# A change to a kernel

A Trainium2 kernel in raw Bass. Each change is traced through the code before it is run; then its result is given, and at the end why.

## The inputs

The reference program's inputs, by name, type and shape:

~~~text
dense_ctx: float32 [512, 16]
ids: int32 [512, 39]
tbl_0: float32 [125000, 16]
tbl_1: float32 [125000, 16]
tbl_2: float32 [1250, 16]
tbl_3: float32 [1250, 16]
tbl_4: float32 [12500, 16]
tbl_5: float32 [1000, 16]
tbl_6: float32 [1250, 16]
tbl_7: float32 [125000, 16]
tbl_8: float32 [1000, 16]
tbl_9: float32 [1000, 16]
tbl_10: float32 [1000, 16]
tbl_11: float32 [1250, 16]
tbl_12: float32 [1250, 16]
tbl_13: float32 [1250, 16]
tbl_14: float32 [1250, 16]
tbl_15: float32 [1250, 16]
tbl_16: float32 [12500, 16]
tbl_17: float32 [1000, 16]
tbl_18: float32 [12500, 16]
tbl_19: float32 [1000, 16]
tbl_20: float32 [1250, 16]
tbl_21: float32 [125000, 16]
tbl_22: float32 [125000, 16]
tbl_23: float32 [125000, 16]
tbl_24: float32 [1250, 16]
tbl_25: float32 [125000, 16]
tbl_26: float32 [125000, 16]
tbl_27: float32 [1000, 16]
tbl_28: float32 [125000, 16]
tbl_29: float32 [12500, 16]
tbl_30: float32 [12500, 16]
tbl_31: float32 [1000, 16]
tbl_32: float32 [1250, 16]
tbl_33: float32 [12500, 16]
tbl_34: float32 [12500, 16]
tbl_35: float32 [125000, 16]
tbl_36: float32 [1250, 16]
tbl_37: float32 [125000, 16]
tbl_38: float32 [1250, 16]
W_top1: float32 [400, 512]
b_top1: float32 [512]
W_top2: float32 [512, 256]
b_top2: float32 [256]
W_top3: float32 [256, 1]
L0_rec_W0: float32 [128, 1521]
L0_rec_b0: float32 [128]
L0_rec_W1: float32 [128, 4992]
L0_rec_b1: float32 [128]
L0_rec_W2: float32 [128, 4992]
L0_rec_b2: float32 [128]
~~~

## The kernel

This version passes the check below.

~~~python
from contextlib import ExitStack
import concourse.bass as bass
from concourse import mybir
F32 = mybir.dt.float32
F32R = mybir.dt.float32r
I32 = mybir.dt.int32
ALU = mybir.AluOpType
ACT = mybir.ActivationFunctionType
AX = mybir.AxisListType
P = 128
BATCH, FIELDS, DIM, HID = 512, 39, 16, 128
CTX = 16
TOP1, TOP2 = 512, 256
TILE_B = P // DIM
TILES = 4
GROUP_B = TILE_B * TILES
GROUP_N = P * TILES
GROUPS = BATCH // GROUP_B
NT = GROUPS * TILES
QUARTERS = P // GROUP_B
PER_Q = -(-FIELDS // QUARTERS)
SHORT_Q = FIELDS - PER_Q * (QUARTERS - 1)
COLS = QUARTERS * PER_Q
REPS, CHUNKS = 3, 7
ROWS = REPS * FIELDS
LAST_ROWS = 2 * FIELDS
HALF = (FIELDS - 1) // 2
BANK_F = 4
BANKS = -(-FIELDS // BANK_F)
LAST_F = FIELDS - BANK_F * (BANKS - 1)
RING = 5
GRAM = FIELDS + 1
ACT_SCALES = (1, 2, 4, 6, 7, 9)
DVE_SCALES = (0, 3, 5, 8)
POOL_SUMS = ((1, 2), (4,), (6,))
DVE_SUMS = ((0, 3), (5,), (7,), (8,))
N_ACT, N_DVE = len(ACT_SCALES), len(DVE_SCALES)
N_POOL_SUM, N_CHAIN, N_TAIL = len(POOL_SUMS), len(DVE_SUMS), 4
CHAIN_AT = {4: 0, 6: 1, 8: 2}
LAST_CHAIN_AT = 0
TAIL_AT = {1: 0, 3: 1, 5: 2, 7: 3}
GRAM_AT = 2
PAIR_SLOTS = ((0, 6), (0, 8), (1, 2), (1, 6), (2, 0), (2, 4), (2, 8))
LAYER0_SLOTS = ((1, 1), (1, 4), (1, 7), (2, 1), (2, 5), (2, 8), (3, 3))
HIGH_SLOT, LOW_SLOT, Z0_SLOT = (3, 4), (3, 5), (3, 8)
DIMS_SLOT, THREE_SLOT, TURN_SLOT, COPY_SLOT = (2, 1), (3, 1), (3, 5), (3, 7)
GATHERS_AT_ONCE = 2
EARLY = 4
def fields_of(m):
    return BANK_F if m < BANKS - 1 else LAST_F
def tower(nc, dense_ctx, ids, table, bases, W_top1, b_top1, W_top2, b_top2, W_top3,
          W0, b0, W1, b1, W2, b2, out):
    ctx = ExitStack()
    with ctx:
        def sb(name, shape, dt=F32):
            return ctx.enter_context(nc.sbuf_tensor(name, shape, dt))
        def pb(name):
            return ctx.enter_context(nc.psum_tensor(name, [P, 512], F32))
        def sem(name):
            return ctx.enter_context(nc.semaphore(name))
        ident = sb("ident", [P, P])
        mask = sb("mask", [P, TILE_B])
        ids_all = sb("ids_all", [P, GROUPS, PER_Q], I32)
        base = sb("base", [P, PER_Q], I32)
        idx = [sb(f"idx{u}", [P, PER_Q], I32) for u in range(2)]
        emb = [sb(f"emb{u}", [P, PER_Q, DIM]) for u in range(2)]
        embq = [sb(f"embq{u}", [P, DIM, PER_Q]) for u in range(2)]
        embt = [sb(f"embt{u}", [GROUP_B, DIM, COLS]) for u in range(2)]
        x0t = [sb(f"x0t{u}", [P, TILES, COLS]) for u in range(2)]
        x0a = sb("x0a", [P, TILES, COLS])
        x0t3 = sb("x0t3", [P, TILES, ROWS])
        x0r = sb("x0r", [ROWS, GROUP_N])
        late = sb("late", [P, CHUNKS * GROUP_N])
        x1h = [sb(f"x1h{u}", [P, GROUP_N], F32R) for u in range(2)]
        x1l = [sb(f"x1l{u}", [P, GROUP_N], F32R) for u in range(2)]
        w0t = sb("w0t", [ROWS, CHUNKS, HID])
        w1h = sb("w1h", [P, FIELDS * HID], F32R)
        w1l = sb("w1l", [P, FIELDS * HID], F32R)
        w2t = sb("w2t", [P, FIELDS, HID])
        prod = [sb(f"prod{m}", [P, BANK_F * HID]) for m in range(BANKS)]
        acc_d = [sb(f"acc_d{u}", [P, BANK_F * HID]) for u in range(2)]
        acc_p = [sb(f"acc_p{u}", [P, BANK_F * HID]) for u in range(2)]
        x2t = [sb(f"x2t{u}", [P, HID]) for u in range(2)]
        bdiag = [sb(f"bdiag{u}", [P, TILE_B, GRAM]) for u in range(2)]
        gram = sb("gram", [P, GRAM, BATCH])
        z0raw = sb("z0raw", [P, BATCH])
        b0c = sb("b0c", [P, 1])
        b2c = sb("b2c", [P, 1])
        b0s = sb("b0s", [P, 1])
        b2s = sb("b2s", [P, 1])
        wt3 = sb("wt3", [P, TOP2 // P])
        bt1 = sb("bt1", [P, TOP1 // P])
        bt2 = sb("bt2", [P, TOP2 // P])
        dctx = sb("dctx", [P, BATCH // P, CTX])
        yrow = x0r[0:1, :]
        flat = gram[:, :, :].rearrange("p c b -> p (c b)")
        w1raw = flat[:, 0:FIELDS * HID]
        w2raw = flat[:, 5120:5120 + FIELDS * HID]
        w0raw = flat[:, 10240:10240 + FIELDS * FIELDS]
        w0sym = flat[:, 12288:12288 + CHUNKS * ROWS]
        pairs = late[0:ROWS, :].rearrange("p (c n) -> p c n", c=CHUNKS)
        wt1 = late[:, 0:3 * TOP1].rearrange("p (c n) -> p c n", c=3)
        wt2 = late[:, 3 * TOP1:3 * TOP1 + TOP1 // P * TOP2].rearrange("p (c n) -> p c n", n=TOP2)
        wt1c = late[0:CTX, 5 * GROUP_N:6 * GROUP_N]
        dctxt = late[0:CTX, 6 * GROUP_N:7 * GROUP_N]
        z0s, z2s = prod[0], prod[1]
        h1 = [prod[2 + c] for c in range(TOP1 // P)]
        h2 = [prod[6 + c] for c in range(TOP2 // P)]
        x0d = nc.dram_tensor("x0_scratch", [2, 2 * FIELDS, GROUP_N], F32, kind="Internal").ap()
        yb = [pb(f"yb{i}") for i in range(RING)]
        p0 = pb("p0")
        pt = pb("pt")
        pg = pb("pg")
        ids_in = sem("ids_in")
        idx_ready = sem("idx_ready")
        gathered = [sem(f"gathered{u}") for u in range(2)]
        embq_ready = sem("embq_ready")
        embt_in = sem("embt_in")
        weights_in = sem("weights_in")
        w2_in = sem("w2_in")
        small_in = sem("small_in")
        b1_in = sem("b1_in")
        dense_in = sem("dense_in")
        consts = sem("consts")
        w0_sym = sem("w0_sym")
        w_turned = sem("w_turned")
        w_hi = sem("w_hi")
        w_lo = sem("w_lo")
        sp_waited = sem("sp_waited")
        x0a_in = sem("x0a_in")
        x0t_in = [sem(f"x0t_in{u}") for u in range(2)]
        x0t3_ready = sem("x0t3_ready")
        x0_turned = sem("x0_turned")
        x0r_ready = sem("x0r_ready")
        x0d_out = sem("x0d_out")
        rolled_in = [sem(f"rolled_in{h}") for h in range(2)]
        pairs_ready = sem("pairs_ready")
        l0_done = sem("l0_done")
        x1h_ready = sem("x1h_ready")
        x1l_ready = sem("x1l_ready")
        z0_ready = sem("z0_ready")
        bank_ready = sem("bank_ready")
        act_scaled = sem("act_scaled")
        dve_scaled = sem("dve_scaled")
        pool_summed = sem("pool_summed")
        chain_summed = sem("chain_summed")
        tail_summed = sem("tail_summed")
        bdiag_ready = sem("bdiag_ready")
        gram_done = sem("gram_done")
        gram_copied = sem("gram_copied")
        z2_done = sem("z2_done")
        z_ready = sem("z_ready")
        ctx_turned = sem("ctx_turned")
        bias_ready = sem("bias_ready")
        h1_done = sem("h1_done")
        h1_ready = sem("h1_ready")
        h2_done = sem("h2_done")
        h2_ready = sem("h2_ready")
        y_done = sem("y_done")
        y_ready = sem("y_ready")
        y_out = sem("y_out")
        def wait_scaled(eng, T, m):
            if m in ACT_SCALES:
                eng.wait_ge(act_scaled, T * N_ACT + ACT_SCALES.index(m) + 1)
            else:
                eng.wait_ge(dve_scaled, T * N_DVE + DVE_SCALES.index(m) + 1)
        def wait_product_free(eng, T, m):
            for k, ms in enumerate(POOL_SUMS):
                if m in ms:
                    eng.wait_ge(pool_summed, T * N_POOL_SUM + k + 1)
            for k, ms in enumerate(DVE_SUMS):
                if m in ms:
                    eng.wait_ge(chain_summed, T * N_CHAIN + k + 1)
            if m == BANKS - 1:
                eng.wait_ge(tail_summed, T * N_TAIL + 1)
        def at_least(T, n):
            return not isinstance(T, int) or T >= n
        W_BANKS = -(-FIELDS // 4)
        W0_BANKS = -(-CHUNKS // 4)
        TURNS = W0_BANKS + 2 * W_BANKS
        block = ctx.enter_context(nc.Block())
        @block.sync
        def _(sp):
            sp.dma_start(base[:, :], bases).then_inc(ids_in, 16)
            for h in range(QUARTERS):
                n = PER_Q if h < QUARTERS - 1 else SHORT_Q
                sp.dma_start(ids_all[h * GROUP_B:(h + 1) * GROUP_B, :, 0:n],
                             ids[:, h * PER_Q:h * PER_Q + n].rearrange("(g b) i -> b g i", b=GROUP_B)).then_inc(ids_in, 16)
            sp.dma_start(w0raw, W0).then_inc(weights_in, 16)
            sp.dma_start(w1raw, W1).then_inc(weights_in, 16)
            sp.dma_start(w2raw, W2).then_inc(w2_in, 16)
            sp.dma_start(dctx[:, :, :], dense_ctx.rearrange("(c p) n -> p c n", p=P)).then_inc(small_in, 16)
            with nc.allow_non_contiguous_dma(reason="a few bias columns"):
                sp.dma_start(wt3[:, :], W_top3.rearrange("(c p) n -> p (c n)", p=P)).then_inc(small_in, 16)
                sp.dma_start(bt1[:, :], b_top1.rearrange("(c p) -> p c", p=P)).then_inc(small_in, 16)
                sp.dma_start(bt2[:, :], b_top2.rearrange("(c p) -> p c", p=P)).then_inc(small_in, 16)
            def samples(g, u):
                for h in range(QUARTERS):
                    sp.dma_start(embt[u][:, :, h * PER_Q:(h + 1) * PER_Q],
                                 embq[u][h * GROUP_B:(h + 1) * GROUP_B, :, :]).then_inc(embt_in, 16)
            def columns(dst, g, u, done):
                for t in range(TILES):
                    sp.dma_start(dst[:, t, :], embt[u][t * TILE_B:(t + 1) * TILE_B, :, :]).then_inc(done, 16)
            def rolled(g, u):
                sp.wait_ge(x0r_ready, g + 1)
                sp.dma_start(x0d[u, :, :], x0r[0:2 * FIELDS, :]).then_inc(x0d_out, 16)
                sp.wait_ge(x0d_out, (g + 1) * 16)
                for h, (c0, c1) in enumerate(((0, EARLY), (EARLY, CHUNKS))):
                    for q in range(REPS):
                        n = c1 - c0 - (1 if q == REPS - 1 and c1 == CHUNKS else 0)
                        first = x0d[u, c0 + CHUNKS * q:c0 + CHUNKS * q + FIELDS, :]
                        row = first.ap[0][0]
                        src = bass.AP(first.tensor, first.offset, [[row, FIELDS], [row, n], [1, GROUP_N]])
                        sp.dma_start(pairs[q * FIELDS:(q + 1) * FIELDS, c0:c0 + n, :], src).then_inc(rolled_in[h], 16)
            def prepare(g, u):
                sp.wait_ge(embq_ready, g + 1)
                samples(g, u)
                if at_least(g, 1):
                    sp.wait_ge(x0t3_ready, g)
                    sp.sem_inc(sp_waited, 1)
                sp.wait_ge(embt_in, (g + 1) * (16 * QUARTERS))
                columns(x0a, g, u, x0a_in)
                rolled(g, u)
            def period(g, u, more=2):
                if more > 0:
                    if at_least(g, 1):
                        sp.wait_ge(act_scaled, g * (TILES * N_ACT))
                        sp.sem_inc(sp_waited, 1)
                        sp.wait_ge(dve_scaled, g * (TILES * N_DVE))
                        sp.wait_ge(bdiag_ready, g * (TILES * N_DVE))
                    columns(x0t[1 - u], g + 1, 1 - u, x0t_in[1 - u])
                if more > 1:
                    prepare(g + 2, u)
            prepare(0, 0)
            columns(x0t[0], 0, 0, x0t_in[0])
            prepare(1, 1)
            period(0, 0)
            period(1, 1)
            with sp.Fori(1, GROUPS // 2 - 1) as it:
                period(it * 2, 0)
                period(it * 2 + 1, 1)
            period(GROUPS - 2, 0, 1)
            sp.wait_ge(l0_done, GROUPS)
            sp.dma_start(wt1, W_top1[0:3 * P, :].rearrange("(c p) n -> p c n", p=P)).then_inc(dense_in, 16)
            sp.dma_start(wt1c, W_top1[3 * P:3 * P + CTX, :]).then_inc(dense_in, 16)
            sp.dma_start(wt2, W_top2.rearrange("(c p) n -> p c n", p=P)).then_inc(dense_in, 16)
            sp.wait_ge(y_ready, 1)
            sp.dma_start(out.rearrange("b n -> n b"), yrow).then_inc(y_out, 16)
            sp.wait_ge(y_out, 16)
        @block.gpsimd
        def _(pool):
            def rows_of(g, u):
                pool.tensor_tensor(idx[u][:, 0:SHORT_Q], ids_all[:, g, 0:SHORT_Q] if isinstance(g, int) else
                                   ids_all[:, bass.ds(g, 1), 0:SHORT_Q].rearrange("p g i -> p (g i)"),
                                   base[:, 0:SHORT_Q], ALU.add).then_inc(idx_ready, 1)
                n = (QUARTERS - 1) * GROUP_B
                pool.tensor_tensor(idx[u][0:n, SHORT_Q:PER_Q], ids_all[0:n, g, SHORT_Q:PER_Q] if isinstance(g, int) else
                                   ids_all[0:n, bass.ds(g, 1), SHORT_Q:PER_Q].rearrange("p g i -> p (g i)"),
                                   base[0:n, SHORT_Q:PER_Q], ALU.add).then_inc(idx_ready, 1)
            def gather(u, i):
                n = P if i < SHORT_Q else (QUARTERS - 1) * GROUP_B
                pool.indirect_dma_start(emb[u][0:n, i, :], None, table[:, :],
                                        bass.IndirectOffsetOnAxis(idx[u][0:n, i:i + 1], 0)).then_inc(gathered[u], 16)
            for u in range(2):
                pool.memset(emb[u][:, :, :], 0.0).then_inc(consts, 1)
            pool.wait_ge(consts, 2)
            pool.wait_ge(ids_in, 16 * (1 + QUARTERS))
            for u in range(2):
                rows_of(u, u)
                pool.wait_ge(idx_ready, 2 * (u + 1))
                for i in range(PER_Q):
                    gather(u, i)
            pool.memset(ident[:, :], 1.0).then_inc(consts, 1)
            pool.memset(mask[:, :], 1.0).then_inc(consts, 1)
            pool.wait_ge(consts, 3)
            pool.affine_select(out=ident[:, :], in_=ident[:, :], compare_op=ALU.is_equal, fill=0.0,
                               base=0, pattern=[[-1, P]], channel_multiplier=1).then_inc(consts, 1)
            pool.wait_ge(consts, 5)
            pool.affine_select(out=mask[:, :], in_=mask[:, :], compare_op=ALU.is_ge, fill=0.0,
                               base=0, pattern=[[-DIM, TILE_B]], channel_multiplier=1).then_inc(consts, 1)
            pool.wait_ge(consts, 6)
            pool.affine_select(out=mask[:, :], in_=mask[:, :], compare_op=ALU.is_ge, fill=0.0,
                               base=DIM - 1, pattern=[[DIM, TILE_B]], channel_multiplier=-1).then_inc(consts, 1)
            pool.wait_ge(consts, 7)
            for u in range(2):
                pool.tensor_copy(bdiag[u][:, :, FIELDS], mask[:, :]).then_inc(consts, 1)
            def tile(g, t, u):
                T = g * TILES + t
                if at_least(T, 2):
                    pool.wait_ge(gram_done, T - 1)
                pool.tensor_tensor(bdiag[t % 2][:, :, 0:FIELDS],
                                   mask[:, :, None].to_broadcast([P, TILE_B, FIELDS]),
                                   x0t[u][:, t, None, 0:FIELDS].to_broadcast([P, TILE_B, FIELDS]),
                                   ALU.mult).then_inc(bdiag_ready, N_DVE)
            def sums(g, t, k):
                T = g * TILES + t
                acc = acc_p[t % 2]
                for m in POOL_SUMS[k]:
                    wait_scaled(pool, T, m)
                if k == 0:
                    if at_least(T, 2):
                        pool.wait_ge(tail_summed, (T - 2) * N_TAIL + 2)
                    a, b = (prod[m][:, :] for m in POOL_SUMS[0])
                    pool.tensor_tensor(acc[:, :], a, b, ALU.add).then_inc(pool_summed, 1)
                else:
                    pool.wait_ge(pool_summed, T * N_POOL_SUM + k)
                    pool.tensor_tensor(acc[:, :], acc[:, :], prod[POOL_SUMS[k][0]][:, :],
                                       ALU.add).then_inc(pool_summed, 1)
            def period(g, u, more):
                pool.wait_ge(x0t_in[u], (g + 2 - u) * (8 * TILES))
                todo = list(range(PER_Q)) if more else []
                if more:
                    pool.wait_ge(embq_ready, g + 1)
                for t in range(TILES):
                    tile(g, t, u)
                    if more and t == 0:
                        rows_of(g + 2, u)
                    for s in range(N_POOL_SUM):
                        if more and t == 0 and s == 0:
                            pool.wait_ge(idx_ready, 2 * (g + 3))
                        sums(g, t, s)
                        for i in todo[:GATHERS_AT_ONCE]:
                            gather(u, i)
                        del todo[:GATHERS_AT_ONCE]
            period(0, 0, True)
            period(1, 1, True)
            with pool.Fori(1, GROUPS // 2 - 1) as it:
                period(it * 2, 0, True)
                period(it * 2 + 1, 1, True)
            period(GROUPS - 2, 0, False)
            period(GROUPS - 1, 1, False)
        @block.scalar
        def _(act):
            with nc.allow_non_contiguous_dma(reason="a few bias columns"):
                act.dma_start(b0c[:, :], b0.rearrange("(p n) -> p n", n=1)).then_inc(small_in, 16)
                act.dma_start(b2c[:, :], b2.rearrange("(p n) -> p n", n=1)).then_inc(small_in, 16)
            act.dma_start(prod[BANKS - 1][:, LAST_F * HID:BANK_F * HID],
                          b1.rearrange("(a h) -> a h", a=1).to_broadcast([P, HID])).then_inc(b1_in, 16)
            for n in range(W0_BANKS + W_BANKS):
                act.wait_ge(w_turned, n + 1)
                if n < W0_BANKS:
                    for i in range(4 * n, min(4 * n + 4, CHUNKS)):
                        rows = ROWS if i < CHUNKS - 1 else LAST_ROWS
                        op = act.activation(w0t[0:rows, i, :], yb[n % RING][0:rows, (i % 4) * HID:(i % 4 + 1) * HID], ACT.Copy)
                    op.then_inc(w_hi, 1)
                else:
                    j = 4 * (n - W0_BANKS)
                    w = min(4, FIELDS - j) * HID
                    act.activation(w1h[:, j * HID:j * HID + w], yb[n % RING][:, 0:w], ACT.Copy).then_inc(w_hi, 1)
            act.wait_ge(small_in, 16 * 6)
            act.activation(b0s[:, :], b0c[:, :], ACT.Copy, scale=float(DIM)).then_inc(bias_ready, 1)
            act.activation(b2s[:, :], b2c[:, :], ACT.Copy, scale=float(DIM)).then_inc(bias_ready, 1)
            def copy_fields(g):
                act.wait_ge(x0_turned, g + 1)
                if at_least(g, 1):
                    act.wait_ge(pairs_ready, g * CHUNKS)
                act.activation(x0r[:, :], pt[0:ROWS, :], ACT.Copy).then_inc(x0r_ready, 1)
            def dims_outside(g, half_g, u):
                act.wait_ge(gathered[u], (half_g + 1) * (16 * PER_Q))
                if at_least(g, 2):
                    act.wait_ge(embt_in, (g - 1) * (16 * QUARTERS))
                act.activation(embq[u][:, :, :], emb[u][:, :, :].rearrange("p i d -> p d i"),
                               ACT.Copy).then_inc(embq_ready, 1)
            def three_times(g):
                act.wait_ge(x0a_in, (g + 1) * (16 * TILES))
                if at_least(g, 1):
                    act.wait_ge(x0_turned, g)
                act.activation(x0t3[:, :, :].rearrange("p t (r j) -> p t r j", r=REPS),
                               x0a[:, :, None, 0:FIELDS].to_broadcast([P, TILES, REPS, FIELDS]),
                               ACT.Copy).then_inc(x0t3_ready, 1)
            def high_part(g, u):
                act.wait_ge(l0_done, g + 1)
                if at_least(g, 2):
                    act.wait_ge(bank_ready, (g - 1) * (TILES * BANKS))
                act.activation(x1h[u][:, :], p0[:, :], ACT.Identity, bias=b0c[:, :]).then_inc(x1h_ready, 1)
            def copy_gram(T):
                act.wait_ge(gram_done, T + 1)
                act.activation(gram[:, :, bass.ds(T * TILE_B, TILE_B)],
                               pg[:, 0:TILE_B * GRAM].rearrange("p (b c) -> p c b", c=GRAM),
                               ACT.Copy).then_inc(gram_copied, 1)
            def scale(g, t, u, m):
                T = g * TILES + t
                if t == 0 and m == ACT_SCALES[0]:
                    act.wait_ge(x0t_in[u], (g + 2 - u) * (8 * TILES))
                act.wait_ge(bank_ready, T * BANKS + m + 1)
                if at_least(T, 1):
                    wait_product_free(act, T - 1, m)
                for i in range(fields_of(m)):
                    j = BANK_F * m + i
                    op = act.activation(prod[m][:, i * HID:(i + 1) * HID], yb[m % RING][:, i * HID:(i + 1) * HID],
                                        ACT.Copy, scale=x0t[u][:, t, j:j + 1])
                op.then_inc(act_scaled, 1)
            def period(g, half_g, u, more):
                for t in range(TILES):
                    T = g * TILES + t
                    for m in range(BANKS):
                        if m in ACT_SCALES:
                            scale(g, t, u, m)
                        if more > 0 and (t, m) == HIGH_SLOT:
                            high_part(g + 1, 1 - u)
                        if more > 1 and (t, m) == DIMS_SLOT:
                            dims_outside(g + 2, half_g + 1, u)
                        if more > 1 and (t, m) == THREE_SLOT:
                            three_times(g + 2)
                        if more > 1 and (t, m) == COPY_SLOT:
                            copy_fields(g + 2)
                        if m == GRAM_AT and at_least(T, 2):
                            copy_gram(T - 2)
            dims_outside(0, 0, 0)
            three_times(0)
            copy_fields(0)
            dims_outside(1, 0, 1)
            three_times(1)
            high_part(0, 0)
            copy_fields(1)
            period(0, 0, 0, 2)
            period(1, 0, 1, 2)
            with act.Fori(1, GROUPS // 2 - 1) as it:
                period(it * 2, it, 0, 2)
                period(it * 2 + 1, it, 1, 2)
            period(GROUPS - 2, GROUPS // 2 - 1, 0, 1)
            period(GROUPS - 1, GROUPS // 2 - 1, 1, 0)
            copy_gram(NT - 2)
            copy_gram(NT - 1)
            act.wait_ge(ctx_turned, 1)
            act.activation(dctxt, pt[0:CTX, :], ACT.Copy).then_inc(z_ready, 1)
            act.wait_ge(z0_ready, GROUPS)
            act.wait_ge(pool_summed, NT * N_POOL_SUM)
            act.wait_ge(tail_summed, NT * N_TAIL)
            act.activation(z0s[:, :], z0raw[:, :], ACT.Identity, bias=b0s[:, :]).then_inc(z_ready, 1)
            act.wait_ge(z2_done, 1)
            act.activation(z2s[:, :], p0[:, :], ACT.Identity, bias=b2s[:, :]).then_inc(z_ready, 1)
            for c in range(TOP1 // P):
                act.wait_ge(h1_done, c + 1)
                act.activation(h1[c][:, :], yb[c][:, :], ACT.Relu, bias=bt1[:, c:c + 1]).then_inc(h1_ready, 1)
            for c in range(TOP2 // P):
                act.wait_ge(h2_done, c + 1)
                act.activation(h2[c][:, :], (pt, pg)[c][:, :], ACT.Relu, bias=bt2[:, c:c + 1]).then_inc(h2_ready, 1)
            act.wait_ge(y_done, 1)
            act.activation(yrow, p0[0:1, :], ACT.Copy).then_inc(y_ready, 1)
        @block.vector
        def _(dve):
            dve.wait_ge(weights_in, 32)
            step = FIELDS + 1
            def cut(at, n):
                return w0raw[:, at:at + step * (n - 1) + 1:step]
            for s in range(HALF + 1):
                at = (s % CHUNKS) * ROWS + (s // CHUNKS) * FIELDS
                n = FIELDS - s
                if s == 0:
                    dve.tensor_copy(w0sym[:, at:at + FIELDS], cut(0, FIELDS)).then_inc(w0_sym, 1)
                else:
                    dve.tensor_tensor(w0sym[:, at:at + n], cut(s, n), cut(FIELDS * s, n), ALU.add).then_inc(w0_sym, 1)
                    dve.tensor_tensor(w0sym[:, at + n:at + FIELDS], cut(step * n + s - FIELDS, s),
                                      cut(step * n + FIELDS * (s - FIELDS), s), ALU.add).then_inc(w0_sym, 1)
            for n in range(W0_BANKS, TURNS):
                k = n - W0_BANKS
                j = 4 * (k % W_BANKS)
                w = min(4, FIELDS - j) * HID
                dve.wait_ge(w_turned, n + 1)
                if k < W_BANKS:
                    dve.wait_ge(w_hi, n + 1)
                    dve.tensor_tensor(w1l[:, j * HID:j * HID + w], yb[n % RING][:, 0:w],
                                      w1h[:, j * HID:j * HID + w].bitcast(F32), ALU.subtract).then_inc(w_lo, 1)
                else:
                    dve.tensor_copy(w2t[:, j:j + w // HID, :].rearrange("p j h -> p (j h)"),
                                    yb[n % RING][:, 0:w]).then_inc(w_lo, 1)
            def pair_chunk(g, c):
                rows = ROWS if c < CHUNKS - 1 else LAST_ROWS
                if c == 0:
                    dve.wait_ge(x0r_ready, g + 1)
                if c in (0, EARLY):
                    dve.wait_ge(rolled_in[c // EARLY], (g + 1) * (16 * REPS))
                dve.tensor_tensor(pairs[0:rows, c, :], pairs[0:rows, c, :], x0r[0:rows, :],
                                  ALU.mult).then_inc(pairs_ready, 1)
            def low_part(g, u):
                dve.wait_ge(x1h_ready, g + 1)
                dve.scalar_tensor_tensor(out=x1l[u][:, :], in0=p0[:, :], scalar=b0c[:, :],
                                         in1=x1h[u][:, :].bitcast(F32), op0=ALU.add,
                                         op1=ALU.subtract).then_inc(x1l_ready, 1)
            def sum_dims(g):
                dve.wait_ge(l0_done, g + 1)
                dve.tensor_reduce(z0raw[:, bass.ds(g * GROUP_B, GROUP_B)],
                                  p0[:, :].rearrange("p (b d) -> p b d", d=DIM), AX.X,
                                  ALU.add).then_inc(z0_ready, 1)
            def scale(g, t, u, m):
                T = g * TILES + t
                n = fields_of(m)
                if t == 0 and m == DVE_SCALES[0]:
                    dve.wait_ge(x0t_in[u], (g + 2 - u) * (8 * TILES))
                dve.wait_ge(bank_ready, T * BANKS + m + 1)
                if at_least(T, 1):
                    wait_product_free(dve, T - 1, m)
                dve.tensor_tensor(prod[m][:, 0:n * HID].rearrange("p (j h) -> p j h", h=HID),
                                  yb[m % RING][:, 0:n * HID].rearrange("p (j h) -> p j h", h=HID),
                                  x0t[u][:, t, BANK_F * m:BANK_F * m + n, None].to_broadcast([P, n, HID]),
                                  ALU.mult).then_inc(dve_scaled, 1)
            def chain_sum(T, p, k):
                acc = acc_d[p]
                for m in DVE_SUMS[k]:
                    wait_scaled(dve, T, m)
                if k == 0:
                    if at_least(T, 2):
                        dve.wait_ge(tail_summed, (T - 1) * N_TAIL)
                    a, b = (prod[m][:, :] for m in DVE_SUMS[0])
                    dve.tensor_tensor(acc[:, :], a, b, ALU.add).then_inc(chain_summed, 1)
                else:
                    dve.wait_ge(chain_summed, T * N_CHAIN + k)
                    dve.tensor_tensor(acc[:, :], acc[:, :], prod[DVE_SUMS[k][0]][:, :],
                                      ALU.add).then_inc(chain_summed, 1)
            def tail_sum(T, p, k):
                acc = acc_d[p]
                if k == 0:
                    dve.wait_ge(chain_summed, (T + 1) * N_CHAIN)
                    wait_scaled(dve, T, BANKS - 1)
                    dve.tensor_tensor(acc[:, :], acc[:, :], prod[BANKS - 1][:, :], ALU.add).then_inc(tail_summed, 1)
                    return
                dve.wait_ge(tail_summed, T * N_TAIL + k)
                if k == 1:
                    dve.wait_ge(pool_summed, (T + 1) * N_POOL_SUM)
                    dve.tensor_tensor(acc[:, :], acc[:, :], acc_p[p][:, :], ALU.add).then_inc(tail_summed, 1)
                elif k == 2:
                    dve.tensor_tensor(acc[:, 0:2 * HID], acc[:, 0:2 * HID], acc[:, 2 * HID:4 * HID],
                                      ALU.add).then_inc(tail_summed, 1)
                else:
                    if at_least(T, 2):
                        dve.wait_ge(gram_done, T - 1)
                    dve.tensor_tensor(x2t[p][:, :], acc[:, 0:HID], acc[:, HID:2 * HID],
                                      ALU.add).then_inc(tail_summed, 1)
            def period(g, u, more):
                for t in range(TILES):
                    T = g * TILES + t
                    for m in range(BANKS):
                        if m in DVE_SCALES:
                            scale(g, t, u, m)
                        if m == LAST_CHAIN_AT and at_least(T, 1):
                            chain_sum(T - 1, (t + 1) % 2, N_CHAIN - 1)
                        if m in CHAIN_AT:
                            chain_sum(T, t % 2, CHAIN_AT[m])
                        if m in TAIL_AT and at_least(T, 1):
                            tail_sum(T - 1, (t + 1) % 2, TAIL_AT[m])
                        if more and (t, m) in PAIR_SLOTS:
                            pair_chunk(g + 1, PAIR_SLOTS.index((t, m)))
                        if more and (t, m) == LOW_SLOT:
                            low_part(g + 1, 1 - u)
                        if more and (t, m) == Z0_SLOT:
                            sum_dims(g + 1)
            for c in range(CHUNKS):
                pair_chunk(0, c)
            low_part(0, 0)
            sum_dims(0)
            dve.wait_ge(b1_in, 16)
            period(0, 0, True)
            period(1, 1, True)
            with dve.Fori(1, GROUPS // 2 - 1) as it:
                period(it * 2, 0, True)
                period(it * 2 + 1, 1, True)
            period(GROUPS - 2, 0, True)
            period(GROUPS - 1, 1, False)
            chain_sum(NT - 1, (NT - 1) % 2, N_CHAIN - 1)
            for k in range(N_TAIL):
                tail_sum(NT - 1, (NT - 1) % 2, k)
        @block.tensor
        def _(pe):
            pe.wait_ge(consts, 9)
            pe.wait_ge(w0_sym, 2 * HALF + 1)
            def wait_bank(n):
                if n < W0_BANKS + RING:
                    if n >= RING:
                        pe.wait_ge(w_hi, n - RING + 1)
                else:
                    pe.wait_ge(w_lo, n - RING - W0_BANKS + 1)
            for n in range(TURNS):
                if n >= RING:
                    wait_bank(n)
                if n == W0_BANKS + W_BANKS:
                    pe.wait_ge(w2_in, 16)
                if n < W0_BANKS:
                    for i in range(4 * n, min(4 * n + 4, CHUNKS)):
                        rows = ROWS if i < CHUNKS - 1 else LAST_ROWS
                        op = pe.transpose(yb[n % RING][0:rows, (i % 4) * HID:(i % 4 + 1) * HID],
                                          w0sym[:, i * ROWS:i * ROWS + rows], ident[:, :])
                else:
                    raw = w1raw if n < W0_BANKS + W_BANKS else w2raw
                    j0 = 4 * ((n - W0_BANKS) % W_BANKS)
                    for j in range(j0, min(j0 + 4, FIELDS)):
                        op = pe.transpose(yb[n % RING][:, (j - j0) * HID:(j - j0 + 1) * HID],
                                          raw[:, j * HID:(j + 1) * HID], ident[:, :])
                op.then_inc(w_turned, 1)
            def turn_fields(g):
                pe.wait_ge(x0t3_ready, g + 1)
                if at_least(g, 1):
                    pe.wait_ge(x0r_ready, g)
                for t in range(TILES):
                    op = pe.transpose(pt[0:ROWS, t * P:(t + 1) * P], x0t3[:, t, :], ident[:, :])
                op.then_inc(x0_turned, 1)
            def layer0(g, c):
                if c == 0 and at_least(g, 1):
                    pe.wait_ge(x1h_ready, g)
                    pe.wait_ge(x1l_ready, g)
                    pe.wait_ge(z0_ready, g)
                rows = ROWS if c < CHUNKS - 1 else LAST_ROWS
                pe.wait_ge(pairs_ready, g * CHUNKS + c + 1)
                op = pe.matmul(p0[:, :], w0t[0:rows, c, :], pairs[0:rows, c, :],
                               start=(c == 0), stop=(c == CHUNKS - 1))
                if c == CHUNKS - 1:
                    op.then_inc(l0_done, 1)
            def gram_product(T, p):
                pe.wait_ge(tail_summed, (T + 1) * N_TAIL)
                pe.wait_ge(bdiag_ready, (T + 1) * N_DVE)
                if at_least(T, 1):
                    pe.wait_ge(gram_copied, T)
                pe.matmul(pg[:, 0:TILE_B * GRAM], x2t[p][:, :],
                          bdiag[p][:, :, :].rearrange("p b c -> p (b c)"),
                          start=True, stop=True).then_inc(gram_done, 1)
            def layer1_bank(g, t, u, m):
                T = g * TILES + t
                if m >= RING:
                    wait_scaled(pe, T, m - RING)
                elif at_least(T, 1):
                    wait_scaled(pe, T - 1, m + BANKS - RING)
                w = fields_of(m) * HID
                at = BANK_F * m * HID
                cols = slice(t * P, (t + 1) * P)
                hi, lo = x1h[u][:, cols], x1l[u][:, cols]
                pe.matmul(yb[m % RING][:, 0:w], hi, w1h[:, at:at + w], start=True, stop=False)
                pe.matmul(yb[m % RING][:, 0:w], hi, w1l[:, at:at + w], start=False, stop=False)
                pe.matmul(yb[m % RING][:, 0:w], lo, w1h[:, at:at + w], start=False,
                          stop=True).then_inc(bank_ready, 1)
            def period(g, u, more):
                pe.wait_ge(x1h_ready, g + 1)
                pe.wait_ge(x1l_ready, g + 1)
                for t in range(TILES):
                    T = g * TILES + t
                    for m in range(BANKS):
                        layer1_bank(g, t, u, m)
                        if m == GRAM_AT and at_least(T, 2):
                            gram_product(T - 2, t % 2)
                        if (t, m) == TURN_SLOT and more > 1:
                            turn_fields(g + 2)
                        if (t, m) in LAYER0_SLOTS and more > 0:
                            layer0(g + 1, LAYER0_SLOTS.index((t, m)))
            turn_fields(0)
            pe.wait_ge(w_hi, W0_BANKS)
            for c in range(CHUNKS):
                layer0(0, c)
            turn_fields(1)
            pe.wait_ge(w_hi, W0_BANKS + W_BANKS)
            pe.wait_ge(w_lo, 2 * W_BANKS)
            period(0, 0, 2)
            period(1, 1, 2)
            with pe.Fori(1, GROUPS // 2 - 1) as it:
                period(it * 2, 0, 2)
                period(it * 2 + 1, 1, 2)
            period(GROUPS - 2, 0, 1)
            period(GROUPS - 1, 1, 0)
            pe.wait_ge(small_in, 16 * 6)
            pe.wait_ge(x0r_ready, GROUPS)
            for c in range(BATCH // P):
                op = pe.transpose(pt[0:CTX, c * P:(c + 1) * P], dctx[:, c, :], ident[:, :])
            op.then_inc(ctx_turned, 1)
            gram_product(NT - 2, 0)
            gram_product(NT - 1, 1)
            pe.wait_ge(gram_copied, NT)
            for j in range(FIELDS):
                op = pe.matmul(p0[:, :], w2t[:, j, :], gram[:, j, :], start=(j == 0), stop=(j == FIELDS - 1))
            op.then_inc(z2_done, 1)
            pe.wait_ge(z_ready, 2)
            pe.wait_ge(dense_in, 16 * 3)
            for c in range(TOP1 // P):
                wait_scaled(pe, NT - 1, BANKS - RING + c)
                cols = slice(c * P, (c + 1) * P)
                pe.matmul(yb[c][:, :], wt1[:, 0, cols], z0s[:, :], start=True, stop=False)
                pe.matmul(yb[c][:, :], wt1[:, 1, cols], gram[:, FIELDS, :], start=False, stop=False)
                pe.matmul(yb[c][:, :], wt1c[:, cols], dctxt, start=False, stop=False)
            pe.wait_ge(z_ready, 3)
            for c in range(TOP1 // P):
                pe.matmul(yb[c][:, :], wt1[:, 2, c * P:(c + 1) * P], z2s[:, :], start=False,
                          stop=True).then_inc(h1_done, 1)
            for c in range(TOP1 // P):
                pe.wait_ge(h1_ready, c + 1)
                for o in range(TOP2 // P):
                    op = pe.matmul((pt, pg)[o][:, :], wt2[:, c, o * P:(o + 1) * P], h1[c][:, :],
                                   start=(c == 0), stop=(c == TOP1 // P - 1))
                    if c == TOP1 // P - 1:
                        op.then_inc(h2_done, 1)
            for c in range(TOP2 // P):
                pe.wait_ge(h2_ready, c + 1)
                op = pe.matmul(p0[0:1, :], wt3[:, c:c + 1], h2[c][:, :], start=(c == 0), stop=(c == TOP2 // P - 1))
            op.then_inc(y_done, 1)
_REST = ["W_top1", "b_top1", "W_top2", "b_top2", "W_top3", "L0_rec_W0", "L0_rec_b0",
         "L0_rec_W1", "L0_rec_b1", "L0_rec_W2", "L0_rec_b2"]
def kernel(**inputs):
    import numpy as _np
    import concourse.bacc as _bacc
    from concourse import mybir as _mybir
    from concourse.bass_utils import run_bass_kernel_spmd as _run
    nc = _bacc.Bacc("TRN2", target_bir_lowering=False, num_devices=1,
                     dynamic_dma_scratch_size=8192)
    arrays, aps = {}, {}
    tables = [_np.asarray(inputs[f"tbl_{j}"]) for j in range(FIELDS)]
    begins = [0]
    for t in tables[:-1]:
        begins.append(begins[-1] + t.shape[0])
    begins += [0] * (COLS - FIELDS)
    laid = {"table": _np.concatenate(tables, axis=0),
            "bases": _np.repeat(_np.array(begins, _np.int32).reshape(QUARTERS, PER_Q), GROUP_B, axis=0)}
    for name in ["dense_ctx", "ids", "table", "bases"] + _REST:
        a = _np.ascontiguousarray(laid[name] if name in laid else inputs[name])
        arrays[f"in_{name}_dram"] = a
        aps[name] = nc.dram_tensor(f"in_{name}_dram", a.shape, _mybir.dt.from_np(a.dtype),
                                   kind="ExternalInput").ap()
    out = nc.dram_tensor("out_0_dram", (BATCH, 1), _mybir.dt.float32, kind="ExternalOutput").ap()
    tower(nc, aps["dense_ctx"], aps["ids"], aps["table"], aps["bases"], *[aps[n] for n in _REST], out)
    r = _run(nc, [arrays], core_ids=[0])
    return r.results[0]["out_0_dram"]
~~~

## The check

Each version is built for the chip and then run in the instruction-level simulator with its race detector on. The run must end, and the outputs must be finite and agree with the reference within bounds. A version can fail by a data race, a semaphore race, a deadlock, NaN or inf, wrong values, a read of memory that it has not written, or a refusal by the build. The simulator fills memory that was never written with NaN and refuses most reads of bytes that still belong to an earlier tile. The race detector takes semaphore waits and drains, with what follows from them, as order. Queue order serves between TensorE's matmuls and transposes, except in the row-tile case below; on another engine it does not order a compute instruction's write after an earlier compute instruction's read, whatever the distance. It also counts as data races, when nothing orders them, two engines on one PSUM bank and 32-partition quadrant, reads included; two matmuls from different row tiles of one tiling mode into one bank and quadrant; and two Pool instructions in which different Q7 cores both read or both write the same 16 partitions, the cores being counted from each operand's start partition. A wait on an engine's compute instruction covers its earlier compute instructions. Most reads of SBUF or PSUM bytes last written under another tensor's name are refused, padding included.

## Change 1, to the kernel above

~~~diff
--- before.py
+++ after.py
@@ -36,15 +36,16 @@
 DVE_SUMS = ((0, 3), (5,), (7,), (8,))
 N_ACT, N_DVE = len(ACT_SCALES), len(DVE_SCALES)
 N_POOL_SUM, N_CHAIN, N_TAIL = len(POOL_SUMS), len(DVE_SUMS), 4
-CHAIN_AT = {4: 0, 6: 1, 8: 2}
-LAST_CHAIN_AT = 0
-TAIL_AT = {1: 0, 3: 1, 5: 2, 7: 3}
-GRAM_AT = 2
-PAIR_SLOTS = ((0, 6), (0, 8), (1, 2), (1, 6), (2, 0), (2, 4), (2, 8))
-LAYER0_SLOTS = ((1, 1), (1, 4), (1, 7), (2, 1), (2, 5), (2, 8), (3, 3))
-HIGH_SLOT, LOW_SLOT, Z0_SLOT = (3, 4), (3, 5), (3, 8)
+SUMS_AT = {0: (("last chain", 3),),
+           3: (("tail", 0), ("chain", 0)),
+           5: (("tail", 1), ("chain", 1), ("tail", 2)),
+           8: (("chain", 2), ("tail", 3))}
+GRAM_AT = 4
+PAIR_SLOTS = ((0, 7), (1, 1), (1, 4), (1, 7), (2, 1), (2, 4), (2, 7))
+LAYER0_SLOTS = ((1, 3), (1, 6), (1, 9), (2, 2), (2, 6), (2, 9), (3, 2))
+HIGH_SLOT, LOW_SLOT, Z0_SLOT = (3, 3), (3, 6), (3, 9)
 DIMS_SLOT, THREE_SLOT, TURN_SLOT, COPY_SLOT = (2, 1), (3, 1), (3, 5), (3, 7)
-GATHERS_AT_ONCE = 2
+FIRST_GATHERS = 4
 EARLY = 4
 def fields_of(m):
     return BANK_F if m < BANKS - 1 else LAST_F
@@ -116,7 +117,8 @@
         gathered = [sem(f"gathered{u}") for u in range(2)]
         embq_ready = sem("embq_ready")
         embt_in = sem("embt_in")
-        weights_in = sem("weights_in")
+        w0_in = sem("w0_in")
+        w1_in = sem("w1_in")
         w2_in = sem("w2_in")
         small_in = sem("small_in")
         b1_in = sem("b1_in")
@@ -186,9 +188,8 @@
                 n = PER_Q if h < QUARTERS - 1 else SHORT_Q
                 sp.dma_start(ids_all[h * GROUP_B:(h + 1) * GROUP_B, :, 0:n],
                              ids[:, h * PER_Q:h * PER_Q + n].rearrange("(g b) i -> b g i", b=GROUP_B)).then_inc(ids_in, 16)
-            sp.dma_start(w0raw, W0).then_inc(weights_in, 16)
-            sp.dma_start(w1raw, W1).then_inc(weights_in, 16)
-            sp.dma_start(w2raw, W2).then_inc(w2_in, 16)
+            sp.dma_start(w0raw, W0).then_inc(w0_in, 16)
+            sp.dma_start(w1raw, W1).then_inc(w1_in, 16)
             sp.dma_start(dctx[:, :, :], dense_ctx.rearrange("(c p) n -> p c n", p=P)).then_inc(small_in, 16)
             with nc.allow_non_contiguous_dma(reason="a few bias columns"):
                 sp.dma_start(wt3[:, :], W_top3.rearrange("(c p) n -> p (c n)", p=P)).then_inc(small_in, 16)
@@ -232,6 +233,7 @@
                 if more > 1:
                     prepare(g + 2, u)
             prepare(0, 0)
+            sp.dma_start(w2raw, W2).then_inc(w2_in, 16)
             columns(x0t[0], 0, 0, x0t_in[0])
             prepare(1, 1)
             period(0, 0)
@@ -261,29 +263,29 @@
                 n = P if i < SHORT_Q else (QUARTERS - 1) * GROUP_B
                 pool.indirect_dma_start(emb[u][0:n, i, :], None, table[:, :],
                                         bass.IndirectOffsetOnAxis(idx[u][0:n, i:i + 1], 0)).then_inc(gathered[u], 16)
+            pool.memset(ident[:, :], 1.0).then_inc(consts, 1)
+            pool.memset(mask[:, :], 1.0).then_inc(consts, 1)
+            pool.wait_ge(consts, 1)
+            pool.affine_select(out=ident[:, :], in_=ident[:, :], compare_op=ALU.is_equal, fill=0.0,
+                               base=0, pattern=[[-1, P]], channel_multiplier=1).then_inc(consts, 1)
+            pool.wait_ge(consts, 3)
+            pool.affine_select(out=mask[:, :], in_=mask[:, :], compare_op=ALU.is_ge, fill=0.0,
+                               base=0, pattern=[[-DIM, TILE_B]], channel_multiplier=1).then_inc(consts, 1)
+            pool.wait_ge(consts, 4)
+            pool.affine_select(out=mask[:, :], in_=mask[:, :], compare_op=ALU.is_ge, fill=0.0,
+                               base=DIM - 1, pattern=[[DIM, TILE_B]], channel_multiplier=-1).then_inc(consts, 1)
+            pool.wait_ge(consts, 5)
+            for u in range(2):
+                pool.tensor_copy(bdiag[u][:, :, FIELDS], mask[:, :]).then_inc(consts, 1)
             for u in range(2):
                 pool.memset(emb[u][:, :, :], 0.0).then_inc(consts, 1)
-            pool.wait_ge(consts, 2)
+            pool.wait_ge(consts, 9)
             pool.wait_ge(ids_in, 16 * (1 + QUARTERS))
             for u in range(2):
                 rows_of(u, u)
                 pool.wait_ge(idx_ready, 2 * (u + 1))
                 for i in range(PER_Q):
                     gather(u, i)
-            pool.memset(ident[:, :], 1.0).then_inc(consts, 1)
-            pool.memset(mask[:, :], 1.0).then_inc(consts, 1)
-            pool.wait_ge(consts, 3)
-            pool.affine_select(out=ident[:, :], in_=ident[:, :], compare_op=ALU.is_equal, fill=0.0,
-                               base=0, pattern=[[-1, P]], channel_multiplier=1).then_inc(consts, 1)
-            pool.wait_ge(consts, 5)
-            pool.affine_select(out=mask[:, :], in_=mask[:, :], compare_op=ALU.is_ge, fill=0.0,
-                               base=0, pattern=[[-DIM, TILE_B]], channel_multiplier=1).then_inc(consts, 1)
-            pool.wait_ge(consts, 6)
-            pool.affine_select(out=mask[:, :], in_=mask[:, :], compare_op=ALU.is_ge, fill=0.0,
-                               base=DIM - 1, pattern=[[DIM, TILE_B]], channel_multiplier=-1).then_inc(consts, 1)
-            pool.wait_ge(consts, 7)
-            for u in range(2):
-                pool.tensor_copy(bdiag[u][:, :, FIELDS], mask[:, :]).then_inc(consts, 1)
             def tile(g, t, u):
                 T = g * TILES + t
                 if at_least(T, 2):
@@ -307,21 +309,20 @@
                     pool.tensor_tensor(acc[:, :], acc[:, :], prod[POOL_SUMS[k][0]][:, :],
                                        ALU.add).then_inc(pool_summed, 1)
             def period(g, u, more):
-                pool.wait_ge(x0t_in[u], (g + 2 - u) * (8 * TILES))
                 todo = list(range(PER_Q)) if more else []
                 if more:
-                    pool.wait_ge(embq_ready, g + 1)
+                    rows_of(g + 2, u)
+                    pool.wait_ge(idx_ready, 2 * (g + 3))
+                    pool.wait_ge(embq_ready, g + 2)
+                pool.wait_ge(x0t_in[u], (g + 2 - u) * (8 * TILES))
                 for t in range(TILES):
                     tile(g, t, u)
-                    if more and t == 0:
-                        rows_of(g + 2, u)
+                    for i in (todo[:FIRST_GATHERS] if t == 0 else ()):
+                        gather(u, todo.pop(0))
                     for s in range(N_POOL_SUM):
-                        if more and t == 0 and s == 0:
-                            pool.wait_ge(idx_ready, 2 * (g + 3))
                         sums(g, t, s)
-                        for i in todo[:GATHERS_AT_ONCE]:
-                            gather(u, i)
-                        del todo[:GATHERS_AT_ONCE]
+                        if todo:
+                            gather(u, todo.pop(0))
             period(0, 0, True)
             period(1, 1, True)
             with pool.Fori(1, GROUPS // 2 - 1) as it:
@@ -336,7 +337,7 @@
                 act.dma_start(b2c[:, :], b2.rearrange("(p n) -> p n", n=1)).then_inc(small_in, 16)
             act.dma_start(prod[BANKS - 1][:, LAST_F * HID:BANK_F * HID],
                           b1.rearrange("(a h) -> a h", a=1).to_broadcast([P, HID])).then_inc(b1_in, 16)
-            for n in range(W0_BANKS + W_BANKS):
+            def copy_weights(n):
                 act.wait_ge(w_turned, n + 1)
                 if n < W0_BANKS:
                     for i in range(4 * n, min(4 * n + 4, CHUNKS)):
@@ -347,9 +348,6 @@
                     j = 4 * (n - W0_BANKS)
                     w = min(4, FIELDS - j) * HID
                     act.activation(w1h[:, j * HID:j * HID + w], yb[n % RING][:, 0:w], ACT.Copy).then_inc(w_hi, 1)
-            act.wait_ge(small_in, 16 * 6)
-            act.activation(b0s[:, :], b0c[:, :], ACT.Copy, scale=float(DIM)).then_inc(bias_ready, 1)
-            act.activation(b2s[:, :], b2c[:, :], ACT.Copy, scale=float(DIM)).then_inc(bias_ready, 1)
             def copy_fields(g):
                 act.wait_ge(x0_turned, g + 1)
                 if at_least(g, 1):
@@ -406,10 +404,17 @@
                             copy_fields(g + 2)
                         if m == GRAM_AT and at_least(T, 2):
                             copy_gram(T - 2)
+            for n in range(W0_BANKS):
+                copy_weights(n)
+            for n in range(W0_BANKS, W0_BANKS + W_BANKS):
+                copy_weights(n)
             dims_outside(0, 0, 0)
             three_times(0)
             copy_fields(0)
             dims_outside(1, 0, 1)
+            act.wait_ge(small_in, 16 * 6)
+            act.activation(b0s[:, :], b0c[:, :], ACT.Copy, scale=float(DIM)).then_inc(bias_ready, 1)
+            act.activation(b2s[:, :], b2c[:, :], ACT.Copy, scale=float(DIM)).then_inc(bias_ready, 1)
             three_times(1)
             high_part(0, 0)
             copy_fields(1)
@@ -440,7 +445,7 @@
             act.activation(yrow, p0[0:1, :], ACT.Copy).then_inc(y_ready, 1)
         @block.vector
         def _(dve):
-            dve.wait_ge(weights_in, 32)
+            dve.wait_ge(w0_in, 16)
             step = FIELDS + 1
             def cut(at, n):
                 return w0raw[:, at:at + step * (n - 1) + 1:step]
@@ -453,7 +458,7 @@
                     dve.tensor_tensor(w0sym[:, at:at + n], cut(s, n), cut(FIELDS * s, n), ALU.add).then_inc(w0_sym, 1)
                     dve.tensor_tensor(w0sym[:, at + n:at + FIELDS], cut(step * n + s - FIELDS, s),
                                       cut(step * n + FIELDS * (s - FIELDS), s), ALU.add).then_inc(w0_sym, 1)
-            for n in range(W0_BANKS, TURNS):
+            def low_weights(n):
                 k = n - W0_BANKS
                 j = 4 * (k % W_BANKS)
                 w = min(4, FIELDS - j) * HID
@@ -533,18 +538,19 @@
                     for m in range(BANKS):
                         if m in DVE_SCALES:
                             scale(g, t, u, m)
-                        if m == LAST_CHAIN_AT and at_least(T, 1):
-                            chain_sum(T - 1, (t + 1) % 2, N_CHAIN - 1)
-                        if m in CHAIN_AT:
-                            chain_sum(T, t % 2, CHAIN_AT[m])
-                        if m in TAIL_AT and at_least(T, 1):
-                            tail_sum(T - 1, (t + 1) % 2, TAIL_AT[m])
+                        for kind, k in SUMS_AT.get(m, ()):
+                            if kind == "chain":
+                                chain_sum(T, t % 2, k)
+                            elif at_least(T, 1):
+                                (tail_sum if kind == "tail" else chain_sum)(T - 1, (t + 1) % 2, k)
                         if more and (t, m) in PAIR_SLOTS:
                             pair_chunk(g + 1, PAIR_SLOTS.index((t, m)))
                         if more and (t, m) == LOW_SLOT:
                             low_part(g + 1, 1 - u)
                         if more and (t, m) == Z0_SLOT:
                             sum_dims(g + 1)
+            for n in range(W0_BANKS, TURNS):
+                low_weights(n)
             for c in range(CHUNKS):
                 pair_chunk(0, c)
             low_part(0, 0)
@@ -562,7 +568,7 @@
                 tail_sum(NT - 1, (NT - 1) % 2, k)
         @block.tensor
         def _(pe):
-            pe.wait_ge(consts, 9)
+            pe.wait_ge(consts, 7)
             pe.wait_ge(w0_sym, 2 * HALF + 1)
             def wait_bank(n):
                 if n < W0_BANKS + RING:
@@ -570,9 +576,11 @@
                         pe.wait_ge(w_hi, n - RING + 1)
                 else:
                     pe.wait_ge(w_lo, n - RING - W0_BANKS + 1)
-            for n in range(TURNS):
+            def turn_weights(n):
                 if n >= RING:
                     wait_bank(n)
+                if n == W0_BANKS:
+                    pe.wait_ge(w1_in, 16)
                 if n == W0_BANKS + W_BANKS:
                     pe.wait_ge(w2_in, 16)
                 if n < W0_BANKS:
@@ -640,7 +648,11 @@
                             turn_fields(g + 2)
                         if (t, m) in LAYER0_SLOTS and more > 0:
                             layer0(g + 1, LAYER0_SLOTS.index((t, m)))
+            for n in range(W0_BANKS + W_BANKS):
+                turn_weights(n)
             turn_fields(0)
+            for n in range(W0_BANKS + W_BANKS, TURNS):
+                turn_weights(n)
             pe.wait_ge(w_hi, W0_BANKS)
             for c in range(CHUNKS):
                 layer0(0, c)
~~~

### Trace

1. Hunks in order.
 - Constants: `SUMS_AT` replaces `CHAIN_AT`/`LAST_CHAIN_AT`/`TAIL_AT` (acc_d, chain_summed, tail_summed). `GRAM_AT` goes 2→4 (pg). PAIR, LAYER0, HIGH, LOW and Z0 slots move (pairs, p0, x1h, x1l). `FIRST_GATHERS = 4`.
 - `weights_in` splits into `w0_in` and `w1_in`; the w2raw DMA moves after `prepare(0, 0)`.
 - Pool prologue: ident, mask and bdiag come before the emb memsets and gathers; `consts` counts are renumbered.
 - Pool period: `rows_of(g + 2, u)` moves to the front, ahead of `embq_ready` (now g+2) and `x0t_in`; gather pacing changes.
 - ACT prologue: `copy_weights` becomes a function; the small_in wait and b0s/b2s move later.
 - DVE: waits only w0_in; `low_weights`; new sum dispatch.
 - PE: waits consts 7; w1_in at n = 2; `turn_fields(0)` sits between w1 and w2 turns.

2. Constants: TILE_B 8, GROUP_B 32, GROUPS 16, PER_Q 10, SHORT_Q 9, BANKS 10, W0_BANKS 2, W_BANKS 10, TURNS 22.

3. Pool consts: memsets make 1 and 2. The wait for 1 covers the ident memset, and ident's select makes 3. The wait for 3 covers the mask memset. Mask selects make 4 and 5 with waits between, and the bdiag copies make 6 and 7. emb memsets make 8 and 9, and the wait for 9 precedes the gathers. PE at 7 has ident and bdiag's last column.

4. Weights: are w1raw and w2raw waited for? DVE reads only w0raw and w0sym before its turned banks. `if n == W0_BANKS: pe.wait_ge(w1_in, 16)` precedes the first w1raw read, and w2_in still guards n = 12.

5. Prologue deadlock: PE turns n = 0..11; n = 5, 6 wait for w_hi 1, 2 and n = 7..11 wait for w_lo 1..5, supplied by ACT and DVE as they go. PE then waits x0t3_ready 1. ACT, after 12 copies, runs dims_outside(0); SP sends embt and x0a; ACT runs three_times(0). PE turns fields, ACT copies x0r, SP finishes rolled(0) and only then issues w2raw. PE waits for w2_in after turn_fields(0), so there is no ring. ACT's small_in wait needs four SP and two ACT DMAs, all issued earlier, and comes before high_part reads b0c. high_part(0,0) needs layer0(0), whose pairs come from rolled(0). The prologue runs through.

6. DVE sums, tile T: m=0 does chain(T-1,3). m=3 does tail(T-1,0), chain(T,0). m=5 does tail(T-1,1), chain(T,1), tail(T-1,2). m=8 does chain(T,2), tail(T-1,3). Counts stay monotone: chain_summed reaches 4T before chain(T,0). Chain 0 needs prod0 and prod3, both scaled by m=3; chain 1 needs prod5. At T=2, chain 0 waits tail_summed 4, tile 0's tails, issued in tile 1 by m=8. T=0 skips everything on T-1. The drain after the loop does chain 3 and four tails. Scale of m=8 waits for chain(T-1,3), already issued at m=0. ACT's m=9 waits for tail(T-1,0), issued at m=3. No DVE wait faces a later DVE instruction.

7. Gram: PE at tile T, m=4 waits tail_summed 4(T-1), issued in tile T-1 at m=8. Pool's tile(T) waits gram_done T-1, that same product. DVE at T, m=5 needs pool sums of T-1, whose tile waited for gram_product(T-3) at PE tile T-1. ACT's copy at m=4 follows PE's m=4, and gram_copied T-2 comes from the tile before. No cycle.

8. Slots: pair chunks at (0,7),(1,1),(1,4),(1,7),(2,1),(2,4),(2,7) all precede their layer0 slots, last at (3,2). HIGH (3,3) follows (3,2); LOW (3,6) waits x1h_ready, so ACT and DVE do not read p0 together; Z0 (3,9) follows LOW on DVE. The next layer0 waits z0_ready. Is pairs overwritten while PE reads it? turn_fields(g+2) at (3,5) still follows (3,2), and SP's rolled goes through x0_turned and x0r_ready. Ordered.

9. Gathers: four at t=0, then one per sum; 4+3+3 = 10 by t=1. ACT's dims_outside at (2,1) waits for them and gets them. emb[u] is overwritten after embq_ready g+2, more than the g+1 needed. In period 0 that is 2, from the two prologue copies; later it is dims_outside(g+1) of the preceding period. No stall.

10. idx[u]: `rows_of(g + 2, u)` writes the indices that group g's gathers read. Formerly `pool.wait_ge(embq_ready, g + 1)` and the x0t_in wait stood before it. What orders the write now?
 - Middle trip g=2: period 1 waited embq_ready 3, so dims_outside(2) had seen gathered[0] = 320. Ordered.
 - g=1: period 0 waited embq_ready 2, so gathered[1] had reached 160. Ordered.
 - g=0: rows_of(2,0) writes idx[0] as period 0's first instruction. Pool's waits so far are those on consts (the last for 9), ids_in, idx_ready 2 and idx_ready 4. None is on gathered[0] or embq_ready.

11. Does idx_ready 4 close it? It covers rows_of(1,1), queued on Pool behind group 0's gathers, so a read made by the Pool instruction itself would be covered. It says nothing about the DMAs' completion. The Trainium skill's DMA page says the completion semaphore is the ordering an author has; it also says the Q7 cores generate these descriptors, but does not say when the index operand counts as released. If it belongs to the DMA until gathered[0] rises, ten gathers read idx[0] while rows_of(2,0) rewrites it. The raised g+2 wait supplies exactly a completion guard for every period but the first.

12. Weighing: everything else closes. The one open place is the first rows_of(2,0) against the prologue gathers' read of idx[0]. No completion wait orders it, and the only rescue is treating the index read as finished with the Pool instruction. The forecast is a data race on idx[0], with real doubt resting on that attribution.

Verdict before the run: it fails with a data race (chance of passing: 42 in 100).

### Result

The version failed with a data race.

~~~text
RaceCondition: Single-core race (core 0)
WRITE(idx0) without proper synchronization with prior op READ(idx0) that updates gathered0 to 16, but this WRITE only waited on gathered0 >= 0.
Prior Instruction I-290 :  PL DMACopy out=[dt.float32@emb0_set:[[160, 128], [1, 16]]] in=[dt.float32@in_table_dram_set:[[16, 1486750], [1, 16]], dt.int32@idx0_set:[[10, 128], [1, 1]], R[Pool_last_index_288]] queue=qPoolDynamic mode=Copy oob_is_err=True cce_op=AluOpType.bypass single_packet=False ant_dge_precooked=False  update:S[gathered0]+=16
Current Instruction I-351 :  PL TensorTensor out=[dt.int32@idx0_set:[[10, 128], [1, 9]]] in=[dt.int32@ids_all_set+20:[[160, 128], [1, 9]], dt.int32@base_set:[[10, 128], [1, 9]]] op=AluOpType.add  update:S[idx_ready]++1
~~~

## Trying a fix

Step 10 found it, with step 11's attribution: I-351 is the first half of `rows_of(2, 0)`, I-290 a prologue gather reading `idx0`, and `gathered0 >= 0` the missing completion wait. Restoring `embq_ready` at `g + 1` before `rows_of` supplies it through `dims_outside(g)` and still computes indices early.

~~~diff
--- before.py
+++ after.py
@@ -312,4 +312,5 @@
                 todo = list(range(PER_Q)) if more else []
                 if more:
+                    pool.wait_ge(embq_ready, g + 1)
                     rows_of(g + 2, u)
                     pool.wait_ge(idx_ready, 2 * (g + 3))
~~~

`embq_ready` 1 follows ACT's wait for `gathered[0]` at 160, so all ten reads of `idx[0]` are over before the rewrite. Later periods inherit the count from the preceding `g + 2` wait. ACT reaches `dims_outside(0)` without Pool's period, so no new deadlock follows, and no count or space changes. The remaining risk is a fault elsewhere in the moved sums, slots or weight turns, hidden by this early stop; their recounted orders close. Chance of passing: 87 in 100.

The patched version passed the check.

The pass confirms that the missing order on `idx[0]` was the fault and that no second one stood behind it for the check; the patched version was not run on a chip. The patch cures it, and `rows_of` stays ahead of the `g + 2` and `x0t_in` waits. Pool gives up starting `rows_of(2, 0)` before `dims_outside(0)` ends; later periods gain no new order. Moving `rows_of` behind the `g + 2` wait should serve too, untested.

## Why change 1 failed

The deciding rule comes from the message: for the checker a gather's read of its index operand ends with the semaphore that the DMA raises, not with a later Pool add's semaphore. Before the change, `pool.wait_ge(embq_ready, g + 1)` stood ahead of `rows_of` and carried that completion order through ACT.

Whether a chip would be harmed is unclear: Pool had passed a wait on an add queued behind these gathers, and the Trainium skill's DMA page has Q7 cores generate such descriptors.

The trace in hindsight. Steps 10 and 11 decided it, and their finding holds. Step 4 says that DVE reads w0sym before its turned banks, while DVE only writes it and PE reads it; the verdict does not rest on that. Step 11 left open whether the index read belongs to the DMA until its completion; the message settles that for the checker, not for a chip. The trace named no second fault, and the patched version showed none.

To carry over. When a rewrite of an indirect DMA's index buffer is moved ahead of a wait, check every trip, the first included, for a wait that follows the completion semaphore of the gathers reading that buffer; a later add's semaphore on the issuing engine did not count for the checker.
